# A change to a kernel

A Trainium2 kernel in raw Bass. Each change is traced through the code before it is run; then its result is given, and at the end why.

## The inputs

From the reference program:

~~~python
kernel_name = 'mk_adj_preln_d1_adj_r2_95023a'
_drawn_inputs = setup_inputs
def setup_inputs(seed: int=0):
    np.random.seed(seed)
    _w = jnp.asarray
    def _rec_inputs():
        import jax
        import jax.numpy as jnp
        _gk = jax.random.key(seed)
        x = -1.394e-06 + 0.9999 * jax.random.normal(jax.random.fold_in(_gk, 1), (4096, 256), jnp.float32)
        _a = jax.random.bernoulli(jax.random.fold_in(_gk, 2), 0.000976562, (4096, 4096))
        _a = jnp.logical_or(_a, jnp.swapaxes(_a, -1, -2))
        _a = jnp.logical_or(_a, jnp.eye(4096, dtype=bool))
        adj = _a
        return (x, adj)
    x, adj = _rec_inputs()
    def _L0_gnn_setup():
        import jax, jax.numpy as jnp
        import numpy as np
        import math
        N = 4096
        D_IN = 256
        LOCAL_D = 256
        GLOBAL_D = 256
        key = jax.random.key(seed)
        ks = jax.random.split(key, 16)
        s = 1.0 / math.sqrt(D_IN)
        adj = jax.random.bernoulli(ks[0], 0.01, (N, N))
        adj = adj | jnp.eye(N, dtype=bool)
        return {'adj_matrix': adj, 'x': jax.random.normal(ks[1], (N, D_IN), jnp.float32), 'masked_x': jax.random.normal(ks[2], (N, D_IN), jnp.float32), 'Wlq': jax.random.normal(ks[3], (D_IN, LOCAL_D), jnp.float32) * s, 'Wlk': jax.random.normal(ks[4], (D_IN, LOCAL_D), jnp.float32) * s, 'Wlv': jax.random.normal(ks[5], (D_IN, D_IN), jnp.float32) * s, 'blv': jax.random.normal(ks[6], (D_IN,), jnp.float32) * 0.01, 'Wgq': jax.random.normal(ks[7], (D_IN, GLOBAL_D), jnp.float32) * s, 'Wgk': jax.random.normal(ks[8], (D_IN, GLOBAL_D), jnp.float32) * s, 'Wgv': jax.random.normal(ks[9], (D_IN, D_IN), jnp.float32) * s, 'bgv': jax.random.normal(ks[10], (D_IN,), jnp.float32) * 0.01, 'Wes': jax.random.normal(ks[11], (D_IN, 1), jnp.float32) * s, 'Wev': jax.random.normal(ks[12], (D_IN, D_IN), jnp.float32) * s, 'bev': jax.random.normal(ks[13], (D_IN,), jnp.float32) * 0.01}
    _L0_gnn_all = _L0_gnn_setup()
    _L0_gnn_in = {k: v for k, v in _L0_gnn_all.items() if k in ('masked_x', 'Wlq', 'Wlk', 'Wlv', 'blv', 'Wgq', 'Wgk', 'Wgv', 'bgv', 'Wes', 'Wev', 'bev')}
    del _L0_gnn_all
    return {'x': x, 'adj': adj, 'L0_gnn_masked_x': _L0_gnn_in['masked_x'], 'L0_gnn_Wlq': _L0_gnn_in['Wlq'], 'L0_gnn_Wlk': _L0_gnn_in['Wlk'], 'L0_gnn_Wlv': _L0_gnn_in['Wlv'], 'L0_gnn_blv': _L0_gnn_in['blv'], 'L0_gnn_Wgq': _L0_gnn_in['Wgq'], 'L0_gnn_Wgk': _L0_gnn_in['Wgk'], 'L0_gnn_Wgv': _L0_gnn_in['Wgv'], 'L0_gnn_bgv': _L0_gnn_in['bgv'], 'L0_gnn_Wes': _L0_gnn_in['Wes'], 'L0_gnn_Wev': _L0_gnn_in['Wev'], 'L0_gnn_bev': _L0_gnn_in['bev']}
def setup_inputs(seed=0):
    import zlib
    import numpy as np
    out = dict(_drawn_inputs(seed))
    spreads = {}
    factors = {'L0_gnn_blv': 8.0,
     'L0_gnn_Wgq': 4.893,
     'L0_gnn_Wgk': 5.133,
     'L0_gnn_Wgv': 2.667,
     'L0_gnn_bgv': 8.0,
     'L0_gnn_bev': 64.0}
    for name, (base, spread) in spreads.items():
        noise = np.random.default_rng([zlib.crc32(name.encode()), seed]).standard_normal(out[name].shape)
        drawn = base * np.exp(spread * noise) if base else spread * noise
        out[name] = jnp.asarray(drawn.astype(out[name].dtype))
    for name, factor in factors.items():
        out[name] = (out[name] * factor).astype(out[name].dtype)
    return out
~~~

## The kernel

This version passes the check below. Parts that the changes do not touch are left out, as marked.

~~~python
from contextlib import ExitStack
import concourse.bass as bass
from concourse import mybir
P = 128
F32, F16, U8, I32 = mybir.dt.float32, mybir.dt.float16, mybir.dt.uint8, mybir.dt.int32
ALU, ACT = mybir.AluOpType, mybir.ActivationFunctionType
AX_X = mybir.AxisListType.X
BLOCK = 512
CPB = BLOCK // P
GROUP = 2 * BLOCK
CPG = GROUP // P
H_SCALE = 2.0 ** 10
Q_TOP = 2.0 ** 12
W_SCALE = 2.0 ** 14
V_SCALE = 2.0 ** 10
LN_P_SCALE = 10.397207708399179
EPS = 1e-5
MASKED = 1e9
TINY = 1e-18
def build(nc, x, adj, mxT, mx, WlqT, WlkT, Wlv, blv, WgqT, WgkT, Wgv, bgv, Wes, Wev, bev, out):
    N, D = x.shape
    T = N // P
    NB = N // BLOCK
    NG = N // GROUP
    DC = D // P
    NP = T // 2
    NPER = NP * NG
    PC = 12
    LAG_E = 5
    LAG_V = 6
    NS = 5
    NPT = 3
    NBI = 3
    XG = 4
    SCALE = float(D) ** -0.5
# ... lines 36 to 41 left out
    with ExitStack() as ctx:
        def sb(name, shape, dt=F32):
            return ctx.enter_context(nc.sbuf_tensor(name, shape, dt))
        def psum(name, shape, dt=F32):
            return ctx.enter_context(nc.psum_tensor(name, shape, dt))
        def sem(name):
            return ctx.enter_context(nc.semaphore(name))
        ps_x = psum("ps_x", [P, 2, BLOCK])
        ps_v = psum("ps_v", [P, BLOCK])
        ps_w = psum("ps_w", [P, BLOCK])
        ps_u = psum("ps_u", [P, 2, 2 * D])
        ps_q = psum("ps_q", [P, 2, 2 * D])
        ps_mean = ps_u[:, 0, 0:DC]
        ps_gstep = ps_u[:, 0, 8:8 + DC]
        ps_side = ps_u[:, 0, 16:24].rearrange("p (n t a) -> p n t a", n=2, t=2)
        ps_gv = ps_u[:, 0, D:2 * D]
        ps_pro = ps_u[:, 1]
        ps_norm = ps_w[:, D:2 * D]
        hT = sb("hT", [P, T, 2 * DC, P], F16)
        hW = sb("hW", [P, NG, 3, 2, BLOCK], F16)
        v_rows = sb("v_rows", [P, T, 2 * D], F16)
        h_rows = v_rows
        s32 = sb("s32", [P, NS, 2, GROUP])
        xg = s32[:, 3:5].rearrange("p s t k -> p (s t k)").rearrange("p (g j d) -> p g j d", g=XG, j=CPB)
# ... lines 66 to 70 left out
        wq_t, wk_t, wgq_t, wgk_t, w_sq = (
            pT_base[:, i * 2 * D:(i + 1) * 2 * D].rearrange("p (c d) -> p c d", c=DC) for i in range(5))
# ... lines 73 to 95 left out
        w_hl = r_base[:, :].bitcast(F16).rearrange("p (a c d) -> p a c d", a=2, c=DC)
# ... lines 97 to 99 left out
        xbar_bc = sb("xbar_bc", [P, DC, P])
        ones16 = sb("ones16", [P, 2], F16)
        ones32 = sb("ones32", [P, P])
        eps_sb = sb("eps_sb", [P, 1])
        xbarT = sb("xbarT", [P, DC])
# ... lines 105 to 125 left out
        mass = sb("mass", [P, 2, 2, 3])
        den = sb("den", [P, 2])
        rden = sb("rden", [P, 2])
        r_u = sb("r_u", [P, 2])
        w3 = sb("w3", [P, 2, 2])
        s_x = [sem(f"s_x{i}") for i in range(XG)]
        s_hT = [sem(f"s_hT{i}") for i in range(XG)]
        s_qT = [sem(f"s_qT{i}") for i in range(2)]
        s_pT = [sem(f"s_pT{i}") for i in range(NPT)]
        s_adj = [sem(f"s_adj{i}") for i in range(2)]
        s_wqk, s_wg, s_wgv, s_wlv, s_wev, s_bc = (
            sem(n) for n in ("s_wqk", "s_wg", "s_wgv", "s_wlv", "s_wev", "s_bc"))
        s_mxq, s_mxq1, s_mxf, s_xm, s_out = (sem(n) for n in ("s_mxq", "s_mxq1", "s_mxf", "s_xm", "s_out"))
# ... lines 139 to 142 left out
        s_wsq, s_wnps, s_wnorm, s_ws, s_whi, s_wlo = (
            sem(n) for n in ("s_wsq", "s_wnps", "s_wnorm", "s_ws", "s_whi", "s_wlo"))
        s_vp, s_vhi, s_vlo = sem("s_vp"), sem("s_vhi"), sem("s_vlo")
        s_xbar, s_gstep, s_gev, s_side, s_sidec, s_ges = (
            sem(n) for n in ("s_xbar", "s_gstep", "s_gev", "s_side", "s_sidec", "s_ges"))
# ... lines 148 to 161 left out
        def plain(g, c, b, hl):
            return hT[:, (2 * g + b) * CPB:(2 * g + b + 1) * CPB, hl * DC + c, :]
        def mixed(g, f, hl):
            return hW[:, g, f, hl]
        A21, A22, A11, A12, S1, S2, S3, S4 = range(8)
        def ring(count, size):
            return 16 * (count // size + 1)
        def wino(p):
            return PC <= p < NPER
        def low_on_dve(u):
            return u // 2 + LAG_E < PC
        V_AT = {3: (0,), 4: (1, 2), 5: (3, 4), 6: (5, 6), 7: (7, 8), 8: (9, 10, 11), 9: (12, 13, 14, 15)}
        def v_bank(n):
            return ps_q[:, 1] if n % 2 else ps_u[:, 1]
        @block.sync
        def _(sp):
            def load_x(g):
                if g >= XG:
                    sp.wait_ge(s_h, CPB * (g - XG + 1))
                    sp.wait_ge(s_bn, CPB * (g - XG + 1))
                sp.dma_start(xg[:, g % XG], x_groups[g]).then_inc(s_x[g % XG], 16)
            def transpose_h(g):
                sp.wait_ge(s_hhi, g + 1)
                sp.wait_ge(s_hlo, g + 1)
                sp.dma_start_transpose(
                    hT[:, g * CPB:(g + 1) * CPB].rearrange("p k c q -> p (k c) q"),
                    h_rows[:, g * CPB:(g + 1) * CPB].rearrange("p k d -> p (k d)")).then_inc(s_hT[g % XG], 16)
            def transpose_q(n):
                sp.wait_ge(s_qlo, n + 1)
                if n >= 2:
                    sp.wait_ge(s_p4, NG * (n - 1))
                    sp.wait_ge(s_p7, NG * (n - 1))
                if NG * n >= PC:
                    sp.dma_start_transpose(qT[:, n % 2], q_hl[:, :, :, :].rearrange("p a f d -> p (a f d)")
                                           ).then_inc(s_qT[n % 2], 16)
                else:
                    sp.dma_start_transpose(qT[:, n % 2, 0:8],
                                           q_hl[:, :, :, :].rearrange("p a f d -> p (a f d)")[:, 0:8 * P]
                                           ).then_inc(s_qT[n % 2], 16)
            def transpose_p(u):
                sp.wait_ge(s_plo, u + 1)
                if u >= NPT:
                    sp.wait_ge(s_pv, u - NPT + 1)
                sp.dma_start_transpose(pT[:, u % NPT].rearrange("p a c q -> p (a c) q"),
                                       p_hl[:, u % 2].rearrange("p a k -> p (a k)")).then_inc(s_pT[u % NPT], 16)
            def load_adj(p):
                if p >= 2:
                    sp.wait_ge(s_bias, 2 * (p - 1))
                n, g = p // NG, p % NG
                sp.dma_start(adj8[:, p % 2], adj_pairs[n][:, :, g * GROUP:(g + 1) * GROUP]).then_inc(s_adj[p % 2], 16)
            def load_mxT_q(n):
                if n == 1:
                    sp.dma_start(mxT_f[:, :, :, :], mxT_pairs[n]).then_inc(s_mxq1, 16)
                    return
                if n >= 2:
                    sp.wait_ge(s_q, n)
                    sp.wait_ge(s_side, 1)
                sp.dma_start(mxT_q[:, :, :, :], mxT_pairs[n]).then_inc(s_mxq, 16)
            def load_mxT_f(n):
                sp.wait_ge(s_side, 1)
                if n >= 1:
                    sp.wait_ge(s_e, n)
                sp.dma_start(mxT_f[:, :, :, :], mxT_pairs[n]).then_inc(s_mxf, 16)
            def load_rows(n):
                sp.wait_ge(s_gstep, 2)
                if n >= 1:
                    sp.wait_ge(s_fin, n)
                sp.dma_start(xm[:, 0], x_pairs[n]).then_inc(s_xm, 16)
                sp.dma_start(xm[:, 1], mx_pairs[n]).then_inc(s_xm, 16)
            def cols(w):
                return w.rearrange("(c p) d -> p c d", p=P)
# ... lines 233 to 244 left out
            for g in range(NB):
# ... lines 246 to 252 left out
                    with nc.allow_non_contiguous_dma(reason="a column of 256 words"):
                        sp.dma_start(mge[:, :, D + 1:D + 2], cols(Wes)).then_inc(s_wgv, 16)
                    load_adj(1)
                if g == 4:
                    load_adj(2)
                if g == 5:
                    transpose_q(1)
                    sp.dma_start(wev_sb[:, :, :], cols(Wev)).then_inc(s_wev, 16)
                    for dst, src in ((blv_b, blv), (bev_b, bev), (bgv_b, bgv)):
                        sp.dma_start(dst[:, :], src.partition_broadcast(P)).then_inc(s_bc, 16)
                if g == 6:
                    load_adj(3)
            load_adj(4)
            load_mxT_q(2)
            for p in range(4, NPER + LAG_V + 3):
                if p + 1 < NPER:
                    load_adj(p + 1)
                if 0 <= p - LAG_E < NPER:
# ... lines 271 to 290 left out
        def _(pool):
            nc.gpsimd.memset(ones16[:, :], 1.0).then_inc(s_const, 1)
            nc.gpsimd.memset(ones32[:, :], 1.0).then_inc(s_const, 1)
            nc.gpsimd.memset(eps_sb[:, :], EPS).then_inc(s_const, 1)
            def h_low(g):
                pool.wait_ge(s_hhi, g + 1)
                nc.gpsimd.tensor_tensor(h_rows[:, g * CPB:(g + 1) * CPB, D:2 * D], h32[:, g % 2],
                                        h_rows[:, g * CPB:(g + 1) * CPB, 0:D], ALU.subtract).then_inc(s_hlo, 1)
            twv = tw[:, :, :].rearrange("p i (j q) -> p i j q", q=P)
            step = [0]
            def forms(out_ap, a, b, op):
                if step[0]:
                    pool.wait_ge(s_tw, step[0])
                nc.gpsimd.tensor_tensor(out_ap, a, b, op).then_inc(s_tw, 1)
                step[0] += 1
            def split(src, hi, lo, done):
                pool.wait_ge(s_tw, step[0])
                nc.gpsimd.tensor_copy(hi, src).then_inc(s_tw, 1)
                step[0] += 1
                pool.wait_ge(s_tw, step[0])
                nc.gpsimd.tensor_tensor(lo, src, hi, ALU.subtract).then_inc(done, 1)
            def keys_t1(g):
                for b in (2 * g, 2 * g + 1):
                    pool.wait_ge(s_hT[b % XG], ring(b, XG))
                if g:
                    pool.wait_ge(s_t4, g)
                forms(twv[:, 0], plain(g, 0, 1, 0), plain(g, 0, 1, 1), ALU.add)
                forms(twv[:, 0], twv[:, 0], plain(g, 0, 0, 0), ALU.subtract)
                forms(twv[:, 0], twv[:, 0], plain(g, 0, 0, 1), ALU.subtract)
                split(tw[:, 0], mixed(g, 0, 0), mixed(g, 0, 1), s_t1)
            def keys_t2(g):
                forms(twv[:, 1], plain(g, 1, 1, 0), plain(g, 1, 1, 1), ALU.add)
                forms(twv[:, 1], twv[:, 1], twv[:, 0], ALU.subtract)
                split(tw[:, 1], mixed(g, 1, 0), mixed(g, 1, 1), s_t2)
            def keys_t4(g):
                pool.wait_ge(s_t1, g + 1)
                pool.wait_ge(s_t2, g + 1)
                forms(twv[:, 0], plain(g, 1, 0, 0), twv[:, 1], ALU.subtract)
                forms(twv[:, 0], twv[:, 0], plain(g, 1, 0, 1), ALU.add)
                split(tw[:, 0], mixed(g, 2, 0), mixed(g, 2, 1), s_t4)
            def keys_t3(g):
                if g == 0:
                    pool.wait_ge(s_t4, NG)
                else:
                    pool.wait_ge(s_t3, g)
                pool.wait_ge(s_p3, PC - NG + g + 1)
                pool.wait_ge(s_p7, PC - NG + g + 1)
                forms(twv[:, 0], plain(g, 1, 1, 0), plain(g, 1, 1, 1), ALU.add)
# ... lines 339 to 350 left out
            def q_low(n):
                pool.wait_ge(s_qhi, n + 1)
                if NG * n >= PC:
                    nc.gpsimd.tensor_tensor(q_hl[:, 1], f32q[:, 1:8], q_hl[:, 0], ALU.subtract).then_inc(s_qlo, 1)
                else:
                    nc.gpsimd.tensor_tensor(q4[:, 1], f32q[:, 0:4], q4[:, 0], ALU.subtract).then_inc(s_qlo, 1)
            q4 = q_hl[:, :, :, :].rearrange("p a f d -> p (a f d)")[:, 0:8 * P].rearrange("p (a f d) -> p a f d", a=2, d=P)
            def p_low(u):
                p = u // 2
                pool.wait_ge(s_phi, u + 1)
                if u and low_on_dve(u - 1):
                    pool.wait_ge(s_plo, u)
                nc.gpsimd.tensor_tensor(p_hl[:, u % 2, 1], s32[:, p % NS, u % 2], p_hl[:, u % 2, 0], ALU.subtract
                                        ).then_inc(s_plo, 1)
            def finish(n):
                pool.wait_ge(s_top, n + 1)
                pool.wait_ge(s_xm, 32 * (n + 1))
                nc.gpsimd.tensor_tensor(t_sb[:, :, :], t_sb[:, :, :], xm[:, 0], ALU.add).then_inc(s_fin, 1)
            for g in range(NB):
                h_low(g)
                if g == 1:
                    q_low(0)
                if g == 4:
                    q_low(1)
                if g == 3:
                    keys_t1(0)
                if g == 5:
                    keys_t2(0)
            keys_t4(0)
            for p in range(4, NPER + LAG_V + 3):
                u = 2 * (p - LAG_E)
                live = 0 <= u < 2 * NPER and not low_on_dve(u)
                n = (p + 2) // NG
                if p % NG == 2 and 2 <= n < NP and NG * n >= PC:
# ... lines 385 to 402 left out
        def _(act):
            def h_deviation(g):
                b = g % XG
                act.wait_ge(s_mv, CPB * (g + 1))
                if g == 0:
                    act.wait_ge(s_const, 3)
                if g >= XG:
                    act.wait_ge(s_rs, g - XG + 1)
                nc.scalar.activation(sd[:, b], mv[:, b, :, 1], ACT.Sqrt, bias=eps_sb[:, 0:1]).then_inc(s_sd, 1)
# ... lines 412 to 419 left out
            def h_high(g):
                act.wait_ge(s_h, CPB * (g + 1))
                nc.scalar.activation(h_rows[:, g * CPB:(g + 1) * CPB, 0:D], h32[:, g % 2], ACT.Copy).then_inc(s_hhi, 1)
            def v_high(n):
                act.wait_ge(s_vp, n + 1)
                nc.scalar.activation(v_rows[:, 2 * n:2 * n + 2, 0:D],
                                     v_bank(n).rearrange("p (k d) -> p k d", k=2), ACT.Copy,
                                     scale=V_SCALE / (H_SCALE * W_SCALE)).then_inc(s_vhi, 1)
            def q_scale(n):
                act.wait_ge(s_cq, n + 1)
                act.wait_ge(s_gsc, n + 1)
                if n >= 1:
                    act.wait_ge(s_qlo, n)
                for t, at in ((1, A21), (0, A11)):
                    nc.scalar.activation(f32q[:, at:at + 2], ps_q[:, t, 0:D].rearrange("p (c d) -> p c d", c=DC),
                                         ACT.Copy, scale=cq[:, n % 2, t:t + 1]).then_inc(s_qf, 1)
            def q_high(n):
                if n >= 1:
                    act.wait_ge(s_qT[(n - 1) % 2], ring(n - 1, 2))
                if NG * n >= PC:
                    act.wait_ge(s_qs, 4 * (n - PC // NG + 1))
                    nc.scalar.activation(q_hl[:, 0], f32q[:, 1:8], ACT.Copy).then_inc(s_qhi, 1)
                else:
                    act.wait_ge(s_qf, 2 * n + 2)
                    nc.scalar.activation(q4[:, 0], f32q[:, 0:4], ACT.Copy).then_inc(s_qhi, 1)
            q4 = q_hl[:, :, :, :].rearrange("p a f d -> p (a f d)")[:, 0:8 * P].rearrange("p (a f d) -> p a f d", a=2, d=P)
            def mask_bias(u):
                p, t = u // 2, u % 2
                n = p // NG
                if t == 0:
                    act.wait_ge(s_adj[p % 2], ring(p, 2))
                    act.wait_ge(s_big, 2 * n + 2)
                if u >= NBI:
                    v = u - NBI
                    if v % 2 == 0:
                        act.wait_ge(s_o11, v // 2 + 1)
                        act.wait_ge(s_o12, v // 2 + 1)
                    else:
                        act.wait_ge(s_o21, v // 2 + 1)
                        act.wait_ge(s_o22, v // 2 + 1)
                nc.scalar.activation(bias[:, u % NBI].rearrange("p b k -> p (b k)"), adj8[:, p % 2, t], ACT.Identity,
                                     bias=big[:, n % 2, 1, t:t + 1], scale=big[:, n % 2, 0, t:t + 1]
                                     ).then_inc(s_bias, 1)
# ... lines 463 to 474 left out
            def side_exp(n):
                for t in range(2):
                    nc.scalar.activation(mass[:, n % 2, t, 1:3], gs_es[:, n % 4, t], ACT.Exp,
                                         bias=negm[:, n % 2, t:t + 1]).then_inc(s_ge, 1)
            def p_high(u):
                p, t = u // 2, u % 2
                act.wait_ge(s_exp, u + 1)
                if u >= 2:
                    act.wait_ge(s_pT[(u - 2) % NPT], ring(u - 2, NPT))
                nc.scalar.activation(p_hl[:, u % 2, 0], s32[:, p % NS, t], ACT.Copy).then_inc(s_phi, 1)
            h_deviation(0)
            for g in range(NB):
# ... lines 487 to 490 left out
                if g == 0:
                    act.wait_ge(s_mps, 1)
                    nc.scalar.activation(m_sb, ps_pro.rearrange("p (c d) -> p c d", c=DC), ACT.Copy,
                                         scale=SCALE).then_inc(s_m, 1)
                if g == 1:
                    q_scale(0)
                    q_high(0)
                    act.wait_ge(s_wlv, 16)
                    nc.scalar.activation(w_sq, wlv_sb, ACT.Square).then_inc(s_wsq, 1)
                if g == 2:
                    act.wait_ge(s_wnorm, 1)
                    nc.scalar.activation(w_norm, w_sq[:, 0], ACT.Sqrt).then_inc(s_wnorm, 1)
                if g == 3:
                    act.wait_ge(s_ws, DC)
                    nc.scalar.activation(w_hl[:, 0], w_sq, ACT.Copy, scale=W_SCALE / 2).then_inc(s_whi, 1)
                    act.wait_ge(s_mps, 2)
                    nc.scalar.activation(g_sb.rearrange("p c d -> p (c d)"), ps_pro, ACT.Copy,
                                         scale=SCALE).then_inc(s_m, 1)
                if g == 4:
                    q_scale(1)
                    q_high(1)
                if g in (2, 4, 6):
                    mask_bias(g - 2)
                    mask_bias(g - 1)
                for n in V_AT.get(g, ()):
                    v_high(n)
            mask_bias(6)
            mask_bias(7)
            for n in V_AT[NB]:
                v_high(n)
            mask_bias(8)
            for p in range(4, NPER + LAG_V + 1):
                if p < NPER:
                    mask_bias(2 * p + 1)
                n = (p + 3) // NG
                u = 2 * (p - LAG_E)
                live = 0 <= u < 2 * NPER
                if live:
# ... lines 529 to 544 left out
        def _(pe):
            def project(n, width):
                if n == 0:
                    pe.wait_ge(s_mxq, 16)
                elif n == 1:
                    pe.wait_ge(s_mxq1, 16)
                else:
                    pe.wait_ge(s_mxq, 16 * n)
                if n >= 1:
                    pe.wait_ge(s_qf, 2 * n)
                if n == 2:
                    pe.wait_ge(s_vlo, T // 2)
                    pe.wait_ge(s_gev, 3)
                if n >= 4:
                    pe.wait_ge(s_c2, 2 * (n - 3))
                src = mxT_f if n == 1 else mxT_q
                for t in range(2):
                    for c in range(DC):
                        last = nc.tensor.matmul(ps_q[:, t, 0:width], src[:, t, c], mge[:, c, 0:width], start=c == 0,
                                                stop=c == DC - 1)
                last.then_inc(s_q, 1)
            def side_scores():
                pe.wait_ge(s_gev, 3)
                pe.wait_ge(s_wgv, 32)
                for n, src in ((0, mxT_q), (1, mxT_f)):
                    for t in range(2):
                        for c in range(DC):
                            last = nc.tensor.matmul(ps_side[:, n, t], src[:, t, c], mge[:, c, D:D + 2], start=c == 0,
                                                    stop=c == DC - 1)
                last.then_inc(s_side, 1)
            def q_form(n, f, hl):
                if NG * n >= PC:
                    return qT[:, n % 2, hl * 7 + f - 1]
                return qT[:, n % 2, hl * 4 + f]
            def product(bank, n, g, f, keys, start, stop):
                nc.tensor.matmul(bank, q_form(n, f, 1), keys(0), start=start, stop=False, skip_group_check=True)
                nc.tensor.matmul(bank, q_form(n, f, 0), keys(1), start=False, stop=False, skip_group_check=True)
                return nc.tensor.matmul(bank, q_form(n, f, 0), keys(0), start=False, stop=stop, skip_group_check=True)
            def classic(p, t, b):
                n, g = p // NG, p % NG
                if g == 0 and t == 0 and b == 0:
                    pe.wait_ge(s_qT[n % 2], ring(n, 2))
                if n == 0:
                    k = 2 * g + b
                    pe.wait_ge(s_hT[k % XG], ring(k, XG))
                bank, free, full = {(0, 0): (ps_w[:, :], s_o11, s_p2), (0, 1): (ps_v[:, :], s_o12, s_p3),
                                    (1, 0): (ps_x[:, 1], s_o21, s_p4), (1, 1): (ps_x[:, 0], s_o22, s_p7)}[t, b]
                if p >= 1:
                    pe.wait_ge(free, p)
                if p == 0 and t == 0 and b == 0:
                    pe.wait_ge(s_wnorm, 1)
                half = (A21, A22) if t else (A11, A12)
                product(bank, n, g, half[0], lambda hl: plain(g, 0, b, hl), True, False)
                product(bank, n, g, half[1], lambda hl: plain(g, 1, b, hl), False, True).then_inc(full, 1)
            def p1(p):
                n, g = p // NG, p % NG
                if g == 0:
                    pe.wait_ge(s_qT[n % 2], ring(n, 2))
                if p == PC:
                    pe.wait_ge(s_o22, PC)
                elif p == PC + 1:
                    pe.wait_ge(s_o21, PC)
                else:
                    pe.wait_ge(s_o21, p - 1)
                product(ps_x[:, p % 2], n, g, A11, lambda hl: plain(g, 0, 0, hl), True, False).then_inc(s_p1, 1)
            def p6(p):
                n, g = p // NG, p % NG
                pe.wait_ge(s_a11, p - PC + 1)
                if n == PC // NG:
                    pe.wait_ge(s_t2, g + 1)
                product(ps_x[:, p % 2], n, g, S2, lambda hl: mixed(g, 1, hl), False, False).then_inc(s_p6, 1)
            def p7(p):
                n, g = p // NG, p % NG
                pe.wait_ge(s_a12, p - PC + 1)
                if n == PC // NG:
                    pe.wait_ge(s_t3, g + 1)
                product(ps_x[:, p % 2], n, g, S3, lambda hl: plain(g, 0, 1, hl), False, False).then_inc(s_p7, 1)
            def p4(p):
                n, g = p // NG, p % NG
                pe.wait_ge(s_o22, p + 1)
                if n == PC // NG:
                    pe.wait_ge(s_t4, g + 1)
                product(ps_x[:, p % 2], n, g, A22, lambda hl: mixed(g, 2, hl), False, True).then_inc(s_p4, 1)
            def p5(p):
                n, g = p // NG, p % NG
                pe.wait_ge(s_o12, p)
                if n == PC // NG:
                    pe.wait_ge(s_t1, g + 1)
                product(ps_v[:, :], n, g, S1, lambda hl: mixed(g, 0, hl), True, False).then_inc(s_p5, 1)
            def p3(p):
                n, g = p // NG, p % NG
                pe.wait_ge(s_a22, p - PC + 1)
                product(ps_v[:, :], n, g, S4, lambda hl: plain(g, 1, 1, hl), False, True).then_inc(s_p3, 1)
            def p2(p):
                n, g = p // NG, p % NG
                pe.wait_ge(s_o11, p)
                product(ps_w[:, :], n, g, A12, lambda hl: plain(g, 1, 0, hl), True, True).then_inc(s_p2, 1)
# ... lines 642 to 682 left out
            def v_product(n):
                if n == 0:
                    pe.wait_ge(s_wlo, 1)
                    pe.wait_ge(s_m, 2)
                if n == 1:
                    pe.wait_ge(s_qf, 4)
                if n >= 2:
                    pe.wait_ge(s_vlo, n - 1)
                k = n // 2
                pe.wait_ge(s_hT[k % XG], ring(k, XG))
                bank = v_bank(n)
                for j in range(2):
                    first = True
                    for h_half, w_half in ((1, 0), (0, 1), (0, 0)):
                        for c in range(DC):
                            last = nc.tensor.matmul(bank[:, j * D:(j + 1) * D], hT[:, 2 * n + j, h_half * DC + c],
                                                    w_hl[:, w_half, c], start=first,
                                                    stop=h_half + w_half == 0 and c == DC - 1)
                            first = False
                last.then_inc(s_vp, 1)
            def mean_columns(g):
                pe.wait_ge(s_hhi, g + 1)
                pe.wait_ge(s_hlo, g + 1)
                for kc in range(g * CPB, (g + 1) * CPB):
                    for c in range(DC):
                        for hl in range(2):
                            at = hl * D + c * P
                            last = nc.tensor.matmul(ps_mean[:, c:c + 1], h_rows[:, kc, at:at + P], ones16[:, 0:1],
                                                    start=kc + c + hl == 0, stop=kc == T - 1 and hl == 1,
                                                    skip_group_check=True)
                if g == NB - 1:
                    last.then_inc(s_xbar, 1)
            def weight_product(left, right):
                for ic in range(DC):
                    for c in range(DC):
                        last = nc.tensor.matmul(ps_pro[:, ic * D:(ic + 1) * D], left[:, c, ic * P:(ic + 1) * P],
                                                right[:, c], start=c == 0, stop=c == DC - 1)
                last.then_inc(s_mps, 1)
# ... lines 721 to 723 left out
            for b in range(NB):
# ... lines 725 to 730 left out
                    pe.wait_ge(s_wsq, 1)
                    for c in range(DC):
                        last = nc.tensor.matmul(ps_norm, ones32[:, :], w_sq[:, c], start=c == 0, stop=c == DC - 1)
                    last.then_inc(s_wnps, 1)
                    pe.wait_ge(s_wg, 32)
                    weight_product(wgk_t, wgq_t)
                if b == 3:
                    project(1, D)
                if b >= 1:
                    for t in range(2):
                        classic((b - 1) // 2, t, (b - 1) % 2)
                for n in V_AT.get(b, ()):
                    v_product(n)
            mean_columns(NB - 1)
            pe.wait_ge(s_gev, 1)
            pe.wait_ge(s_m, 2)
            for ic in range(DC):
                for c in range(DC):
                    last = nc.tensor.matmul(ps_gstep[:, ic:ic + 1], g_sb[:, c, ic * P:(ic + 1) * P],
                                            xbarT[:, c:c + 1], start=c == 0, stop=c == DC - 1)
            last.then_inc(s_gstep, 1)
            for t in range(2):
                classic(3, t, 1)
            for n in V_AT[NB]:
                v_product(n)
            side_scores()
            pe.wait_ge(s_gev, 4)
            for c in range(DC):
                last = nc.tensor.matmul(ps_gv, xbar_bc[:, c], wgv_sb[:, c], start=c == 0, stop=c == DC - 1)
            last.then_inc(s_gstep, 1)
            for p in range(4, NPER + LAG_V + 2):
                es = p % NG == 3 and 0 <= (p - 11) // NG < NP
                if p < PC:
# ... lines 764 to 800 left out
        def _(dve):
            def h_stats(g):
                b = g % XG
                dve.wait_ge(s_x[b], 16 * (g // XG + 1))
                for j in range(CPB):
                    nc.vector.bn_stats(st6[:, b, j], xg[:, b, j]).then_inc(s_bn, 1)
                for j in range(CPB):
                    dve.wait_ge(s_bn, CPB * g + j + 1)
                    nc.vector.bn_aggr(mv[:, b, j], st6[:, b, j]).then_inc(s_mv, 1)
            def h_scales(g):
                b = g % XG
                dve.wait_ge(s_sd, g + 1)
                nc.vector.reciprocal(rs[:, b], sd[:, b]).then_inc(s_rs, 1)
                dve.wait_ge(s_rs, g + 1)
                if g >= XG:
                    dve.wait_ge(s_h, CPB * (g - XG + 1))
                nc.vector.tensor_scalar(rs_h[:, b], rs[:, b], H_SCALE, None, ALU.mult).then_inc(s_rsh, 1)
                dve.wait_ge(s_rsh, g + 1)
                dve.wait_ge(s_mv, CPB * (g + 1))
                nc.vector.scalar_tensor_tensor(nb_h[:, b], mv[:, b, :, 0], -1.0, rs_h[:, b], ALU.mult, ALU.mult
                                               ).then_inc(s_nb, 1)
            def q_rows(n):
                k = 4 * n
                dve.wait_ge(s_q, n + 1)
                nc.vector.tensor_reduce(rmax[:, :], ps_q[:, :, 0:D], AX_X, ALU.max, apply_absolute_value=True
                                        ).then_inc(s_rowscale, 1)
                if n >= 2:
                    nc.vector.tensor_copy(gs_es[:, n % 4], ps_q[:, :, D:D + 2]).then_inc(s_gsc, 1)
                else:
                    dve.sem_inc(s_gsc, 1)
                dve.wait_ge(s_rowscale, k + 1)
                nc.vector.tensor_scalar(rclamp[:, :], rmax[:, :], TINY, None, ALU.max).then_inc(s_rowscale, 1)
                dve.wait_ge(s_rowscale, k + 2)
                nc.vector.tensor_scalar(rpow[:, :].bitcast(I32), rclamp[:, :].bitcast(I32), 0x7F800000, None,
                                        ALU.bitwise_and).then_inc(s_rowscale, 1)
                dve.wait_ge(s_rowscale, k + 3)
                nc.vector.tensor_scalar(cinv[:, :], rpow[:, :], 1.0 / Q_TOP, None, ALU.mult).then_inc(s_rowscale, 1)
                nc.vector.tensor_scalar(invc[:, n % 4], rpow[:, :], 1.0 / (Q_TOP * H_SCALE), None, ALU.mult
                                        ).then_inc(s_invc, 1)
                dve.wait_ge(s_rowscale, k + 4)
                nc.vector.reciprocal(cq[:, n % 2], cinv[:, :]).then_inc(s_cq, 1)
                dve.wait_ge(s_cq, n + 1)
                if n >= 2:
                    dve.wait_ge(s_bias, 2 * NG * (n - 1))
                for i, sign in enumerate((1.0, -1.0)):
                    nc.vector.tensor_scalar(big[:, n % 2, i], cq[:, n % 2], sign * MASKED * H_SCALE, None, ALU.mult
                                            ).then_inc(s_big, 1)
                if n >= 2:
                    side_top(n)
            def side_top(n):
                dve.wait_ge(s_gsc, n + 1)
                nc.vector.tensor_tensor(ges[:, n % 4], gs_es[:, n % 4, :, 0], gs_es[:, n % 4, :, 1], ALU.max
                                        ).then_inc(s_ges, 1)
# ... lines 854 to 863 left out
            def out11(p):
                dve.wait_ge(s_p2, p + 1)
                if wino(p):
                    dve.wait_ge(s_a11, p - PC + 1)
                out_block(p, 0, 0, ps_w[:, :], s_o11)
            def out12(p):
                dve.wait_ge(s_p3, p + 1)
                if wino(p):
                    dve.wait_ge(s_a12, p - PC + 1)
                out_block(p, 0, 1, ps_v[:, :], s_o12)
            def out21(p):
                dve.wait_ge(s_p4, p + 1)
                out_block(p, 1, 0, ps_x[:, p % 2 if wino(p) else 1], s_o21)
            def out22(p):
                dve.wait_ge(s_p7, p + 1)
                if wino(p):
                    dve.wait_ge(s_a22, p - PC + 1)
                out_block(p, 1, 1, ps_x[:, p % 2 if wino(p) else 0], s_o22)
            def add11(p):
                dve.wait_ge(s_p1, p - PC + 1)
                dve.wait_ge(s_bias, 2 * p + 1)
                at = bias[:, (2 * p) % NBI, 0]
                nc.vector.tensor_tensor(at, ps_x[:, p % 2], at, ALU.add).then_inc(s_a11, 1)
            def add12(p):
                dve.wait_ge(s_p6, p - PC + 1)
                dve.wait_ge(s_bias, 2 * p + 1)
                at = bias[:, (2 * p) % NBI, 1]
                nc.vector.tensor_tensor(at, ps_x[:, p % 2], at, ALU.add).then_inc(s_a12, 1)
            def add22(p):
                dve.wait_ge(s_p5, p - PC + 1)
                dve.wait_ge(s_bias, 2 * p + 2)
                at = bias[:, (2 * p + 1) % NBI, 1]
                nc.vector.tensor_tensor(at, ps_v[:, :], at, ALU.add).then_inc(s_a22, 1)
# ... lines 897 to 909 left out
            def p_low(u):
                p = u // 2
                dve.wait_ge(s_phi, u + 1)
                nc.vector.tensor_tensor(p_hl[:, u % 2, 1], s32[:, p % NS, u % 2], p_hl[:, u % 2, 0], ALU.subtract
                                        ).then_inc(s_plo, 1)
# ... lines 915 to 941 left out
            def local_rows(n):
                dve.wait_ge(s_pv, 2 * NG * (n + 1))
                dve.wait_ge(s_ru, n + 1)
                if n >= 1:
                    dve.wait_ge(s_out, 16 * n)
                for t in range(2):
                    nc.vector.scalar_tensor_tensor(t_sb[:, t], ps_u[:, n % 2, t * D:(t + 1) * D], r_u[:, t:t + 1],
                                                   v_unscale[:, :], ALU.mult, ALU.mult).then_inc(s_c1, 1)
            def es_rows(n):
                dve.wait_ge(s_e, n + 1)
                for t in range(2):
                    dve.wait_ge(s_r, 4 * n + 2 * t + 2)
                    nc.vector.scalar_tensor_tensor(r12[:, t], ps_q[:, t, 0:D], w3[:, t, 1:2], r12[:, t], ALU.mult,
                                                   ALU.add).then_inc(s_c2, 1)
            def row_sum(n):
                dve.wait_ge(s_c1, 2 * n + 2)
                dve.wait_ge(s_c2, 2 * n + 2)
                nc.vector.tensor_tensor(t_sb[:, :, :], t_sb[:, :, :], r12[:, :, :], ALU.add).then_inc(s_f, 1)
            def row_top(n):
                dve.wait_ge(s_f, n + 1)
                dve.wait_ge(s_xm, 32 * (n + 1))
                nc.vector.tensor_tensor(t_sb[:, :, :], t_sb[:, :, :], xm[:, 1], ALU.max).then_inc(s_top, 1)
            def v_low(n):
                dve.wait_ge(s_vhi, n + 1)
                nc.vector.scalar_tensor_tensor(
                    v_rows[:, 2 * n:2 * n + 2, D:2 * D], v_bank(n).rearrange("p (k d) -> p k d", k=2),
                    V_SCALE / (H_SCALE * W_SCALE), v_rows[:, 2 * n:2 * n + 2, 0:D], ALU.mult, ALU.subtract
                    ).then_inc(s_vlo, 1)
            h_stats(0)
            h_scales(0)
            h_stats(1)
            for g in range(NB):
                if g + 1 < NB:
                    h_scales(g + 1)
                if g == 1:
                    q_rows(0)
                if g + 2 < NB:
                    h_stats(g + 2)
                if g == 1:
                    dve.wait_ge(s_wnps, 1)
                    nc.vector.tensor_scalar(w_sq[:, 0], ps_norm, TINY * TINY, None, ALU.max).then_inc(s_wnorm, 1)
                if g == 2:
                    dve.wait_ge(s_wnorm, 2)
                    nc.vector.tensor_scalar(v_unscale[:, :].bitcast(I32), w_norm.bitcast(I32), 0x7F800000, None,
                                            ALU.bitwise_and).then_inc(s_wnorm, 1)
                    nc.vector.tensor_scalar(w_inv.bitcast(I32), w_norm.bitcast(I32), 0x7F800000, 0x7F800000,
                                            ALU.bitwise_and, ALU.bitwise_xor).then_inc(s_wnorm, 1)
                    dve.wait_ge(s_wnorm, 4)
                    for c in range(DC):
                        nc.vector.tensor_tensor(w_sq[:, c], wlv_sb[:, c], w_inv, ALU.mult).then_inc(s_ws, 1)
                if g == 3:
                    q_rows(1)
                    dve.wait_ge(s_whi, 1)
                    nc.vector.scalar_tensor_tensor(w_hl[:, 1], w_sq, W_SCALE / 2, w_hl[:, 0], ALU.mult, ALU.subtract
                                                   ).then_inc(s_wlo, 1)
                if g >= 3:
                    p, b = (g - 3) // 2, (g - 3) % 2
                    if b == 0:
                        out11(p)
                        out21(p)
                    else:
                        out12(p)
                        out22(p)
                for n in V_AT.get(g, ()):
                    v_low(n)
            out12(2)
            out22(2)
            out11(3)
            out21(3)
            dve.wait_ge(s_xbar, 1)
            nc.vector.tensor_scalar(xbarT[:, :], ps_mean, 1.0 / (N * H_SCALE), None, ALU.mult).then_inc(s_gev, 1)
            for n in V_AT[NB]:
                v_low(n)
            dve.wait_ge(s_gstep, 1)
            nc.vector.tensor_copy(mge[:, :, D:D + 1], ps_gstep.rearrange("p (c a) -> p c a", a=1)).then_inc(s_gev, 1)
            dve.wait_ge(s_gev, 1)
            for c in range(DC):
                nc.vector.tensor_scalar(xbar_bc[:, c], ones32[:, :], xbarT[:, c:c + 1], None, ALU.mult).then_inc(s_gev, 1)
            out12(3)
            out22(3)
            for p in range(4, NPER + LAG_V + 3):
                n = p // NG - 1
                if p == 4:
                    dve.wait_ge(s_gstep, 2)
                    for k in range(2):
                        nc.vector.tensor_copy(gs_es[:, k], ps_side[:, k]).then_inc(s_sidec, 1)
                    dve.wait_ge(s_bc, 48)
                    nc.vector.tensor_tensor(gv_b[:, :], ps_gv, bgv_b[:, :], ALU.add).then_inc(s_gev, 1)
                    dve.wait_ge(s_gev, 5)
                    nc.vector.tensor_tensor(gv_b[:, :], gv_b[:, :], blv_b[:, :], ALU.subtract).then_inc(s_gev, 1)
                    nc.vector.tensor_tensor(bev_b[:, :], bev_b[:, :], blv_b[:, :], ALU.subtract).then_inc(s_gev, 1)
                    dve.wait_ge(s_sidec, 2)
                    side_top(0)
# ... lines 1035 to 1100 left out
def kernel(x, adj, L0_gnn_masked_x, L0_gnn_Wlq, L0_gnn_Wlk, L0_gnn_Wlv, L0_gnn_blv, L0_gnn_Wgq, L0_gnn_Wgk,
# ... lines 1102 to 1106 left out
    N, D = mx.shape
# ... lines 1108 to 1126 left out
    args = [nc.dram_tensor(name, a.shape, mybir.dt.from_np(a.dtype), kind="ExternalInput").ap()
            for name, a in arrays.items()]
    args.append(nc.dram_tensor("out", (N, D), F32, kind="ExternalOutput").ap())
# ... lines 1130 to 1132 left out
~~~

## The check

Each version is built for the chip and then run in the instruction-level simulator with its race detector on. The run must end, and the outputs must be finite and agree with the reference within bounds. A version can fail by a data race, a semaphore race, a deadlock, NaN or inf, wrong values, a read of memory that it has not written, or a refusal by the build. The simulator fills memory that was never written with NaN and refuses most reads of bytes that still belong to an earlier tile.

## Change 1, to the kernel above

~~~diff
--- before.py
+++ after.py
@@ -56,7 +56,7 @@
         ps_side = ps_u[:, 0, 16:24].rearrange("p (n t a) -> p n t a", n=2, t=2)
         ps_gv = ps_u[:, 0, D:2 * D]
         ps_pro = ps_u[:, 1]
-        ps_norm = ps_w[:, D:2 * D]
+        ps_norm = ps_x[:, 0, D:2 * D]
         hT = sb("hT", [P, T, 2 * DC, P], F16)
         hW = sb("hW", [P, NG, 3, 2, BLOCK], F16)
         v_rows = sb("v_rows", [P, T, 2 * D], F16)
@@ -129,7 +129,7 @@
         r_u = sb("r_u", [P, 2])
         w3 = sb("w3", [P, 2, 2])
         s_x = [sem(f"s_x{i}") for i in range(XG)]
-        s_hT = [sem(f"s_hT{i}") for i in range(XG)]
+        s_hT = [sem(f"s_hT{i}") for i in range(NB)]
         s_qT = [sem(f"s_qT{i}") for i in range(2)]
         s_pT = [sem(f"s_pT{i}") for i in range(NPT)]
         s_adj = [sem(f"s_adj{i}") for i in range(2)]
@@ -170,7 +170,7 @@
             return PC <= p < NPER
         def low_on_dve(u):
             return u // 2 + LAG_E < PC
-        V_AT = {3: (0,), 4: (1, 2), 5: (3, 4), 6: (5, 6), 7: (7, 8), 8: (9, 10, 11), 9: (12, 13, 14, 15)}
+        V_AT = {5: (0, 1), 6: (2, 3, 4), 7: (5, 6, 7), 8: (8, 9, 10, 11), 9: (12, 13, 14, 15)}
         def v_bank(n):
             return ps_q[:, 1] if n % 2 else ps_u[:, 1]
         @block.sync
@@ -185,7 +185,7 @@
                 sp.wait_ge(s_hlo, g + 1)
                 sp.dma_start_transpose(
                     hT[:, g * CPB:(g + 1) * CPB].rearrange("p k c q -> p (k c) q"),
-                    h_rows[:, g * CPB:(g + 1) * CPB].rearrange("p k d -> p (k d)")).then_inc(s_hT[g % XG], 16)
+                    h_rows[:, g * CPB:(g + 1) * CPB].rearrange("p k d -> p (k d)")).then_inc(s_hT[g], 16)
             def transpose_q(n):
                 sp.wait_ge(s_qlo, n + 1)
                 if n >= 2:
@@ -256,12 +256,11 @@
                 if g == 4:
                     load_adj(2)
                 if g == 5:
-                    transpose_q(1)
                     sp.dma_start(wev_sb[:, :, :], cols(Wev)).then_inc(s_wev, 16)
                     for dst, src in ((blv_b, blv), (bev_b, bev), (bgv_b, bgv)):
                         sp.dma_start(dst[:, :], src.partition_broadcast(P)).then_inc(s_bc, 16)
-                if g == 6:
-                    load_adj(3)
+            transpose_q(1)
+            load_adj(3)
             load_adj(4)
             load_mxT_q(2)
             for p in range(4, NPER + LAG_V + 3):
@@ -311,7 +310,7 @@
                 nc.gpsimd.tensor_tensor(lo, src, hi, ALU.subtract).then_inc(done, 1)
             def keys_t1(g):
                 for b in (2 * g, 2 * g + 1):
-                    pool.wait_ge(s_hT[b % XG], ring(b, XG))
+                    pool.wait_ge(s_hT[b], 16)
                 if g:
                     pool.wait_ge(s_t4, g)
                 forms(twv[:, 0], plain(g, 0, 1, 0), plain(g, 0, 1, 1), ALU.add)
@@ -370,12 +369,9 @@
                 h_low(g)
                 if g == 1:
                     q_low(0)
-                if g == 4:
-                    q_low(1)
-                if g == 3:
-                    keys_t1(0)
-                if g == 5:
-                    keys_t2(0)
+            q_low(1)
+            keys_t1(0)
+            keys_t2(0)
             keys_t4(0)
             for p in range(4, NPER + LAG_V + 3):
                 u = 2 * (p - LAG_E)
@@ -497,28 +493,31 @@
                     q_high(0)
                     act.wait_ge(s_wlv, 16)
                     nc.scalar.activation(w_sq, wlv_sb, ACT.Square).then_inc(s_wsq, 1)
-                if g == 2:
+                if g in (2, 3, 4):
+                    mask_bias(g - 2)
+                if g == 4:
                     act.wait_ge(s_wnorm, 1)
                     nc.scalar.activation(w_norm, w_sq[:, 0], ACT.Sqrt).then_inc(s_wnorm, 1)
-                if g == 3:
-                    act.wait_ge(s_ws, DC)
-                    nc.scalar.activation(w_hl[:, 0], w_sq, ACT.Copy, scale=W_SCALE / 2).then_inc(s_whi, 1)
                     act.wait_ge(s_mps, 2)
                     nc.scalar.activation(g_sb.rearrange("p c d -> p (c d)"), ps_pro, ACT.Copy,
                                          scale=SCALE).then_inc(s_m, 1)
-                if g == 4:
-                    q_scale(1)
-                    q_high(1)
-                if g in (2, 4, 6):
-                    mask_bias(g - 2)
-                    mask_bias(g - 1)
-                for n in V_AT.get(g, ()):
-                    v_high(n)
+                if g in (6, 7):
+                    mask_bias(g - 3)
+                if g == 6:
+                    act.wait_ge(s_ws, DC)
+                    nc.scalar.activation(w_hl[:, 0], w_sq, ACT.Copy, scale=W_SCALE / 2).then_inc(s_whi, 1)
+            mask_bias(5)
+            for n in V_AT[5]:
+                v_high(n)
+            q_scale(1)
+            q_high(1)
             mask_bias(6)
             mask_bias(7)
-            for n in V_AT[NB]:
+            for n in V_AT[6]:
                 v_high(n)
             mask_bias(8)
+            for n in V_AT[7] + V_AT[8]:
+                v_high(n)
             for p in range(4, NPER + LAG_V + 1):
                 if p < NPER:
                     mask_bias(2 * p + 1)
@@ -554,7 +553,7 @@
                     pe.wait_ge(s_qf, 2 * n)
                 if n == 2:
                     pe.wait_ge(s_vlo, T // 2)
-                    pe.wait_ge(s_gev, 3)
+                    pe.wait_ge(s_gev, 4)
                 if n >= 4:
                     pe.wait_ge(s_c2, 2 * (n - 3))
                 src = mxT_f if n == 1 else mxT_q
@@ -564,7 +563,7 @@
                                                 stop=c == DC - 1)
                 last.then_inc(s_q, 1)
             def side_scores():
-                pe.wait_ge(s_gev, 3)
+                pe.wait_ge(s_gev, 4)
                 pe.wait_ge(s_wgv, 32)
                 for n, src in ((0, mxT_q), (1, mxT_f)):
                     for t in range(2):
@@ -586,12 +585,12 @@
                     pe.wait_ge(s_qT[n % 2], ring(n, 2))
                 if n == 0:
                     k = 2 * g + b
-                    pe.wait_ge(s_hT[k % XG], ring(k, XG))
+                    pe.wait_ge(s_hT[k], 16)
                 bank, free, full = {(0, 0): (ps_w[:, :], s_o11, s_p2), (0, 1): (ps_v[:, :], s_o12, s_p3),
                                     (1, 0): (ps_x[:, 1], s_o21, s_p4), (1, 1): (ps_x[:, 0], s_o22, s_p7)}[t, b]
                 if p >= 1:
                     pe.wait_ge(free, p)
-                if p == 0 and t == 0 and b == 0:
+                if p == 0 and t == 1 and b == 1:
                     pe.wait_ge(s_wnorm, 1)
                 half = (A21, A22) if t else (A11, A12)
                 product(bank, n, g, half[0], lambda hl: plain(g, 0, b, hl), True, False)
@@ -689,7 +688,7 @@
                 if n >= 2:
                     pe.wait_ge(s_vlo, n - 1)
                 k = n // 2
-                pe.wait_ge(s_hT[k % XG], ring(k, XG))
+                pe.wait_ge(s_hT[k], 16)
                 bank = v_bank(n)
                 for j in range(2):
                     first = True
@@ -734,14 +733,16 @@
                     last.then_inc(s_wnps, 1)
                     pe.wait_ge(s_wg, 32)
                     weight_product(wgk_t, wgq_t)
-                if b == 3:
-                    project(1, D)
                 if b >= 1:
                     for t in range(2):
                         classic((b - 1) // 2, t, (b - 1) % 2)
+                if b == 2:
+                    project(1, D)
                 for n in V_AT.get(b, ()):
                     v_product(n)
             mean_columns(NB - 1)
+            for t in range(2):
+                classic(3, t, 1)
             pe.wait_ge(s_gev, 1)
             pe.wait_ge(s_m, 2)
             for ic in range(DC):
@@ -749,12 +750,9 @@
                     last = nc.tensor.matmul(ps_gstep[:, ic:ic + 1], g_sb[:, c, ic * P:(ic + 1) * P],
                                             xbarT[:, c:c + 1], start=c == 0, stop=c == DC - 1)
             last.then_inc(s_gstep, 1)
-            for t in range(2):
-                classic(3, t, 1)
             for n in V_AT[NB]:
                 v_product(n)
             side_scores()
-            pe.wait_ge(s_gev, 4)
             for c in range(DC):
                 last = nc.tensor.matmul(ps_gv, xbar_bc[:, c], wgv_sb[:, c], start=c == 0, stop=c == DC - 1)
             last.then_inc(s_gstep, 1)
@@ -967,6 +965,13 @@
                     v_rows[:, 2 * n:2 * n + 2, D:2 * D], v_bank(n).rearrange("p (k d) -> p k d", k=2),
                     V_SCALE / (H_SCALE * W_SCALE), v_rows[:, 2 * n:2 * n + 2, 0:D], ALU.mult, ALU.subtract
                     ).then_inc(s_vlo, 1)
+            def out_pair(k):
+                if k % 2 == 0:
+                    out11(k // 2)
+                    out21(k // 2)
+                else:
+                    out12(k // 2)
+                    out22(k // 2)
             h_stats(0)
             h_scales(0)
             h_stats(1)
@@ -977,10 +982,10 @@
                     q_rows(0)
                 if g + 2 < NB:
                     h_stats(g + 2)
-                if g == 1:
+                if g == 3:
                     dve.wait_ge(s_wnps, 1)
                     nc.vector.tensor_scalar(w_sq[:, 0], ps_norm, TINY * TINY, None, ALU.max).then_inc(s_wnorm, 1)
-                if g == 2:
+                if g == 5:
                     dve.wait_ge(s_wnorm, 2)
                     nc.vector.tensor_scalar(v_unscale[:, :].bitcast(I32), w_norm.bitcast(I32), 0x7F800000, None,
                                             ALU.bitwise_and).then_inc(s_wnorm, 1)
@@ -989,36 +994,31 @@
                     dve.wait_ge(s_wnorm, 4)
                     for c in range(DC):
                         nc.vector.tensor_tensor(w_sq[:, c], wlv_sb[:, c], w_inv, ALU.mult).then_inc(s_ws, 1)
-                if g == 3:
-                    q_rows(1)
+                if g >= 3:
+                    out_pair(g - 3)
+                if g == 6:
                     dve.wait_ge(s_whi, 1)
                     nc.vector.scalar_tensor_tensor(w_hl[:, 1], w_sq, W_SCALE / 2, w_hl[:, 0], ALU.mult, ALU.subtract
                                                    ).then_inc(s_wlo, 1)
-                if g >= 3:
-                    p, b = (g - 3) // 2, (g - 3) % 2
-                    if b == 0:
-                        out11(p)
-                        out21(p)
-                    else:
-                        out12(p)
-                        out22(p)
-                for n in V_AT.get(g, ()):
-                    v_low(n)
-            out12(2)
-            out22(2)
-            out11(3)
-            out21(3)
+            for n in V_AT[5]:
+                v_low(n)
+            q_rows(1)
+            out_pair(5)
+            for n in V_AT[6]:
+                v_low(n)
+            out_pair(6)
+            for n in V_AT[7]:
+                v_low(n)
             dve.wait_ge(s_xbar, 1)
             nc.vector.tensor_scalar(xbarT[:, :], ps_mean, 1.0 / (N * H_SCALE), None, ALU.mult).then_inc(s_gev, 1)
+            dve.wait_ge(s_gev, 1)
+            for c in range(DC):
+                nc.vector.tensor_scalar(xbar_bc[:, c], ones32[:, :], xbarT[:, c:c + 1], None, ALU.mult).then_inc(s_gev, 1)
+            out_pair(7)
             for n in V_AT[NB]:
                 v_low(n)
             dve.wait_ge(s_gstep, 1)
             nc.vector.tensor_copy(mge[:, :, D:D + 1], ps_gstep.rearrange("p (c a) -> p c a", a=1)).then_inc(s_gev, 1)
-            dve.wait_ge(s_gev, 1)
-            for c in range(DC):
-                nc.vector.tensor_scalar(xbar_bc[:, c], ones32[:, :], xbarT[:, c:c + 1], None, ALU.mult).then_inc(s_gev, 1)
-            out12(3)
-            out22(3)
             for p in range(4, NPER + LAG_V + 3):
                 n = p // NG - 1
                 if p == 4:
~~~

### Trace

1. The hunks, in order.
 - `ps_norm` moves from `ps_w` to `ps_x[:, 0, D:2 * D]`.
 - `s_hT` grows from 4 to 8 semaphores. The transposes, `keys_t1`, `classic` and `v_product` use one per group, at value 16.
 - `V_AT` starts at 5 with `(0, 1)`; the value products move later.
 - SP: `transpose_q(1)` and `load_adj(3)` move behind the group loop.
 - Pool: `q_low(1)`, `keys_t1(0)` and `keys_t2(0)` move behind the loop.
 - ACT: mask biases are spread out, the weight-norm work moves later, and `q_scale(1)`/`q_high(1)` go behind `v_high` of `V_AT[5]`.
 - PE: the `s_gev` waits become 4. The `s_wnorm` wait in `classic` moves to t=1, b=1. `project(1, D)` moves to b == 2 and `classic(3, t, 1)` moves ahead of gstep.
 - DVE: `out_pair` is new, `q_rows(1)` moves behind `v_low` of `V_AT[5]`, and `xbar_bc` moves ahead of the `mge` copy.

2. `ps_norm`. Its new bank is `ps_x[:, 0]`, which `classic` uses only for (t, b) = (1, 1). Is the norm read before that product overwrites it? The DVE read at g == 3, `nc.vector.tensor_scalar(w_sq[:, 0], ps_norm, ...)`, increments `s_wnorm`. `classic(0, 1, 1)` runs at b = 2 and has `if p == 0 and t == 1 and b == 1: pe.wait_ge(s_wnorm, 1)`. The norm matmuls precede it on PE, as they sit above the `classic` call of the loop body. Products of b = 1 use `ps_w` and `ps_x[:, 1]`, which are other banks. DVE reaches that read before `out_pair(0)`, and the read needs only `s_wnps`. No cycle here.

3. `s_hT`. Each of 8 semaphores gets one increment of 16, and the printed waits ask for 16 with index b, k or `n // 2`, all at most 7. That closes for the printed uses; the body of `keys_t3` is partly left out.

4. `s_gev`. The new order is 1 for `xbarT`, 2 and 3 for `xbar_bc`, and 4 for the `mge` copy. `side_scores` reads `mge` column D and waits for 4. The gv matmuls that follow on PE read `xbar_bc`, covered by the same wait. DVE's `dve.wait_ge(s_gev, 5)` still counts the addition of `bgv_b`. The gstep matmul needs `s_gev` 1, which DVE gives after `s_xbar`. Consistent.

5. The weight chain. ACT at g = 4 waits `s_wnorm` 1 (DVE g = 3). DVE at g = 5 waits `s_wnorm` 2 (ACT g = 4), then issues the `s_ws` increments before `out_pair(2)`. ACT at g = 6 waits `s_ws` DC after `mask_bias(3)`. DVE at g = 6 waits `s_whi` 1 and issues `s_wlo`. `mask_bias(3)` has v = 0 and needs `s_o11` and `s_o12` at 1, which DVE gives at g = 3 and g = 4. No cycle. The weight views' aliases stand on lines left out, so their new lifetimes cannot be settled here.

6. PE at b = 5. `classic(2, 0, 0)` and `classic(2, 1, 0)` wait for `s_o11` and `s_o21` at 2, given by DVE `out_pair(2)` at g = 5. That needs the biases of units 2 and 3, ready once ACT passes `mask_bias(3)` at g = 6. Then `V_AT[5]` makes PE call `v_product(0)` and `v_product(1)`. For n = 0 the waits are `s_wlo` 1 (DVE g = 6), `s_m` 2 (ACT g = 4) and `s_hT[0]`. All can be met, so `s_vp` becomes 1.

7. Question: does `v_product(1)` start? Its bank is `v_bank(1)`, that is `ps_q[:, 1]`, which `project(1, D)` filled at b = 2. The unchanged guard is `if n == 1: pe.wait_ge(s_qf, 4)`. The printed increments of `s_qf` stand in `q_scale`: one per t, so 2 for `q_scale(0)` and 4 only after both instructions of `q_scale(1)`. `q_high`'s `act.wait_ge(s_qf, 2 * n + 2)` and `project`'s `pe.wait_ge(s_qf, 2 * n)` agree with that count. PE therefore stands at `s_qf` = 2 until ACT runs `q_scale(1)`.

8. Where is `q_scale(1)` on ACT now? After the loop the order is `mask_bias(5)`, then `for n in V_AT[5]: v_high(n)`, then `q_scale(1)`. With `V_AT[5] = (0, 1)` ACT runs `v_high(0)`, then `v_high(1)`, whose wait is `act.wait_ge(s_vp, n + 1)`, so `s_vp` >= 2. That value comes from the last matmul of `v_product(1)`, which has not started. The Trainium skill's page "PSUM — Partial Sum Buffer" says the ScalarE and VectorE queues are strict FIFO; a later `q_scale(1)` cannot overtake the blocked wait in the same stream.

9. Could DVE break the cycle? Behind its loop it runs `v_low(0)` and then `v_low(1)`, with `dve.wait_ge(s_vhi, n + 1)`, so it needs `s_vhi` 2 from `v_high(1)`. `q_rows(1)` comes after that, and `q_scale(1)` additionally needs `s_cq` 2 from it. DVE thus hangs on the same link and forms a second cycle: `v_product(1)` -> `v_high(1)` -> `v_low(1)` -> `q_rows(1)` -> `q_scale(1)` -> `v_product(1)`.

10. Is the stop really reached, and does nothing else raise `s_qf`? DVE's g = 7 work is `out_pair(4)`, that is `out11(2)` and `out21(2)`. It needs the products of `classic(2, ·, 0)`, issued before `v_product(0)`, and bias units 4 and 5. `mask_bias(5)` has v = 2 and needs `s_o11` and `s_o12` at 2, given by DVE g = 5 and g = 6. So each engine reaches its blocked wait. Were `s_qf` raised from an omitted line, `q_high`'s wait would no longer mean its own scaling, so that reading is not supported by the printed code.

11. Remaining places. SP's `transpose_q(1)` waits for `s_qlo` 2, and Pool's `q_low(1)` for `s_qhi` 2; both hang behind `q_scale(1)`. They only join the queue of waiters. `project(1, D)` at b = 2 needs `s_qf` 2 from ACT g = 1 and closes.

12. Weighing. The certain fault on every schedule is the cycle of steps 7 to 9: PE at b = 5 waits for `s_qf` 4, while ACT sits in `v_high(1)` for `s_vp` 2. The open point of step 5 about aliased weight views is only possible, and no line shows it. The forecast is that PE, ACT and DVE stop for ever shortly after the group loop, and the run is reported as a deadlock.

Verdict before the run: it deadlocks (chance of passing: 3 in 100).

### Result

The version deadlocked.

~~~text
DeadlockException: Deadlock detected!
simulate(): machine quiescent with 9 timeline(s) still parked — deadlock:
  Core 0: ACT waits for PE, PE waits for ACT.
  Core 0: ACT is stuck at I-1574 (Activation, kernel.py:421): s_vp (Sem148) is 1 and must be >= 2. PE I-3009 (Matmult, kernel.py:697) would add 1, but comes 12 instructions after I-2997, where PE is stuck; 14 more instructions would add to it.
  Core 0: PE is stuck at I-2997 (EventSemaphore, just before kernel.py:697): s_qf (Sem163) is 2 and must be >= 4. ACT I-1578 (Activation, kernel.py:430) would add 1, but comes 2 instructions after I-1574, where ACT is stuck; 29 more instructions would add to it.
  Core 0: SP is stuck at I-112 (DmaTransposeAnt, kernel.py:198): s_qlo (Sem166) is 1 and must be >= 2. PL I-881 (TensorTensor, kernel.py:355) would add 1, but PL is stuck at it; 14 more instructions would add to it.
  Core 0: PL is stuck at I-881 (TensorTensor, kernel.py:355): s_qhi (Sem165) is 1 and must be >= 2. ACT I-1582 (Activation, kernel.py:440) would add 1, but comes 5 instructions after I-1574, where ACT is stuck; 14 more instructions would add to it.
  Core 0: DVE is stuck at I-8692 (TensorScalarPtr, kernel.py:964): s_vhi (Sem149) is 1 and must be >= 2. ACT I-1574 (Activation, kernel.py:421) would add 1, but ACT is stuck at it; 14 more instructions would add to it.
~~~

## Trying a fix

Steps 7 to 9 found it: PE stands before `v_product(1)` with `s_qf` 2 of 4, ACT in `v_high(1)` with `s_vp` 1 of 2, DVE in `v_low(1)`. Value product 1 must follow `q_scale(1)`; regrouping it in `V_AT` moves it on all three engines.

~~~diff
--- before.py
+++ after.py
@@ -171,5 +171,5 @@
         def low_on_dve(u):
             return u // 2 + LAG_E < PC
-        V_AT = {5: (0, 1), 6: (2, 3, 4), 7: (5, 6, 7), 8: (8, 9, 10, 11), 9: (12, 13, 14, 15)}
+        V_AT = {5: (0,), 6: (1, 2, 3, 4), 7: (5, 6, 7), 8: (8, 9, 10, 11), 9: (12, 13, 14, 15)}
         def v_bank(n):
             return ps_q[:, 1] if n % 2 else ps_u[:, 1]
~~~

DVE now needs only `v_high(0)` before `q_rows(1)`, and ACT reaches `q_scale(1)` without `v_product(1)`. At b == 6 PE then finds `s_qf` 4. `mask_bias(7)` needs `out_pair(5)`, which precedes `v_low(1)`, so no new cycle shows; all sixteen products remain, in order. The guard on `ps_q[:, 1]` stays. The main risk is a race over weight, key or bias views aliased on left-out lines, which the deadlock may have hidden. Chance of passing: 84 in 100.

The patched version passed the check.

The pass confirms that regrouping `V_AT` ends the stall and that no race over aliased views shows in the simulator; the patched version was not run on a chip. It cures the fault: the guard on `ps_q[:, 1]` stays. It gives up value product 1 at b = 5. Issuing `q_rows(1)` ahead of `v_low(1)` and `q_scale(1)` ahead of `v_high(1)` is another place to mend.

## Why change 1 failed

The rule comes from the reuse of a bank: `v_product(1)` overwrites what `project(1, D)` left in `ps_q[:, 1]`, so the scaling that reads it, and the row maxima that feed the scaling, may wait for nothing that the value product gives. Before the change `q_rows(1)` at g == 3 stood ahead of `v_low(1)` on DVE, and `q_scale(1)` at g == 4 stood ahead of `v_high(1)` on ACT.

A chip would hang as well: the Trainium skill's page on debugging hangs lists an unsatisfiable set of semaphore waits as a cause.

The trace in hindsight. The forecast was right, and by the cause reported. Steps 7 and 8 decided it, and step 9 foretold DVE's stop in `v_low(1)`, step 11 those of SP and Pool at `s_qlo` and `s_qhi`. The closing words of step 12, "shortly after the group loop", are loose: ACT and DVE stop behind their loops, but PE stops inside its own at b = 5, as the same step says.

Step 5 left the aliases of the weight views open because their lines are left out, and step 3 left `keys_t3` open. The patched version keeps the norm and weight order and the eight `s_hT` semaphores, and it passes in the simulator, which settles both doubts for the check but not for a chip.

To carry over. When work that frees a buffer, such as a PSUM bank, comes to stand behind other work on its engine, list every wait that counts its increments and check that no instruction now ahead of it, there or on an engine that feeds it, needs what stands behind such a wait.
